# A change to a kernel

A Trainium2 kernel in raw Bass. Each change is traced through the code before it is run; then its result is given, and at the end why.

## The inputs

From the reference program:

~~~python
kernel_name = 'mk_adj_resnorm_d1_adj_r2_788ee5'
_drawn_inputs = setup_inputs
def setup_inputs(seed: int=0):
    np.random.seed(seed)
    _w = jnp.asarray
    def _rec_inputs():
        import jax
        import jax.numpy as jnp
        _gk = jax.random.key(seed)
        x = -0.0002422 + 1 * jax.random.normal(jax.random.fold_in(_gk, 1), (32, 256, 512), jnp.float32)
        _a = jax.random.bernoulli(jax.random.fold_in(_gk, 2), 0.0625, (32, 256, 256))
        adj = _a.astype(jnp.int32)
        return (x, adj)
    x, adj = _rec_inputs()
    def _L0_gnn_setup():
        import jax, jax.numpy as jnp
        import numpy as np
        IN_DIM = 512
        OUT_DIM = 512
        BATCH = 128
        NUM_OBJS = 100
        key = jax.random.key(seed)
        k1, k2, k3, k4, k5 = jax.random.split(key, 5)
        stdv = 1.0 / np.sqrt(OUT_DIM)
        feature = jax.random.normal(k1, (BATCH, NUM_OBJS, IN_DIM), dtype=jnp.float32)
        graph = jax.random.randint(k2, (BATCH, NUM_OBJS, NUM_OBJS), 0, 2, dtype=jnp.int32)
        weight = jax.random.uniform(k3, (IN_DIM, OUT_DIM), dtype=jnp.float32, minval=-stdv, maxval=stdv)
        wq = jax.random.uniform(k4, (IN_DIM, OUT_DIM), dtype=jnp.float32, minval=-stdv, maxval=stdv)
        wk = jax.random.uniform(k5, (IN_DIM, OUT_DIM), dtype=jnp.float32, minval=-stdv, maxval=stdv)
        return {'feature': feature, 'graph': graph, 'weight': weight, 'wq': wq, 'wk': wk}
    _L0_gnn_all = _L0_gnn_setup()
    _L0_gnn_in = {k: v for k, v in _L0_gnn_all.items() if k in ('weight', 'wq', 'wk')}
    del _L0_gnn_all
    return {'x': x, 'adj': adj, 'L0_gnn_weight': _L0_gnn_in['weight'], 'L0_gnn_wq': _L0_gnn_in['wq'], 'L0_gnn_wk': _L0_gnn_in['wk']}
def setup_inputs(seed=0):
    import zlib
    import numpy as np
    out = dict(_drawn_inputs(seed))
    spreads = {}
    factors = {}
    for name, (base, spread) in spreads.items():
        noise = np.random.default_rng([zlib.crc32(name.encode()), seed]).standard_normal(out[name].shape)
        drawn = base * np.exp(spread * noise) if base else spread * noise
        out[name] = jnp.asarray(drawn.astype(out[name].dtype))
    for name, factor in factors.items():
        out[name] = (out[name] * factor).astype(out[name].dtype)
    return out
~~~

## The kernel

This version passes the check below. Parts that the changes do not touch are left out, as marked.

~~~python
from contextlib import ExitStack
import concourse.bass as bass
from concourse import mybir
ALU = mybir.AluOpType
ACT = mybir.ActivationFunctionType
F32 = mybir.dt.float32
F32R = mybir.dt.float32r
I32 = mybir.dt.int32
P = 128
EPS = 1e-5
P1, P7, P6, P5, P2, P3, P4 = range(7)
HALVES = 14
DONE = {(P2, 0): 1, (P1, 0): 2, (P1, 1): 3, (P7, 0): 4, (P6, 0): 5, (P6, 1): 6, (P7, 1): 7, (P5, 0): 8,
        (P5, 1): 9, (P2, 1): 10, (P3, 0): 11, (P3, 1): 12, (P4, 0): 13, (P4, 1): 14}
COPIES = 6
SUMS = 3
A11, A12, A21, A22 = range(4)
A_ORDER = (A11, A21, A12, A22)
S1, S2, S3, S4 = range(4)
S_ORDER = (S3, S2, S1, S4)
B11, B12, B21, B22, T1, T2, T3, D4 = range(8)
W_ORDER = (T1, T3, T2, D4)
G_PLACE = {B11: 0, B21: 1, B22: 2, T1: 3, T2: 4, T3: 5, D4: 6}
def gnn_resnorm(nc: bass.Bass, x, x_t, adj_t, w, wq_t, wk_t, out):
    B, N, D = x.shape
    PAIRS = B // 2
    K = D // P
    M = N // P
    R = 2 * M
# ... lines 30 to 35 left out
    with ExitStack() as ctx:
        def sb(name, shape, dt=F32):
            return ctx.enter_context(nc.sbuf_tensor(name, shape, dt))
        def bank(name):
            return ctx.enter_context(nc.psum_tensor(name, [P, 2, N], F32))
        def sem(name):
            return ctx.enter_context(nc.semaphore(name))
# ... lines 43 to 46 left out
        xt = sb("xt", [P, 4, 2, N])
        xs = sb("xs", [P, 4, 2, N])
        a_hi = sb("a_hi", [P, 2, 4, 2, N], F32R)
        a_lo = sb("a_lo", [P, 2, 4, 2, N], F32R)
# ... lines 51 to 54 left out
        parts = sb("parts", [P, 6, 2, N])
# ... lines 56 to 60 left out
        p_hi = sb("p_hi", [P, R, N], F32R)
        p_lo = sb("p_lo", [P, R, N], F32R)
        squares = sb("squares", [P, D])
        g_hi = sb("g_hi", [P, 7, 2, N], F32R)
        g_lo = sb("g_lo", [P, 7, 2, N], F32R)
# ... lines 66 to 69 left out
        var_eps = sb("var_eps", [P, R])
        rstd = sb("rstd", [P, R])
        minus_half = sb("minus_half", [P, R])
        c1, c2, c3, c22, c11, c21 = (parts[:, i] for i in range(6))
        w_raw, wq_raw = xn[:, 1], xn[:, 0]
        wk_raw = parts[:, 0:4].rearrange("q k j n -> q k (j n)")
        g_raw = wk_raw
        wq_hi, wq_lo = t_hi, t_lo
        wk_hi, wk_lo = a_hi[:, 1], a_lo[:, 1]
        def raw_block(raw, b):
            h, j = b // 2, b % 2
            return raw[:, 2 * h:2 * h + 2, j * N:(j + 1) * N]
        def g_sum(b):
            return xn[:, 0, b - T1].rearrange("q (j n) -> q j n", j=2)
        def w_sum(b):
            return raw_block(w_raw, {T1: B11, T2: B22, T3: B12, D4: B21}[b])
        chain = ctx.enter_context(nc.psum_tensor("chain", [P, 2, 2, N], F32))
        bank_y, bank_z = bank("bank_y"), bank("bank_z")
        chain_t, chain_v = chain[:, :, 0], chain[:, :, 1]
# ... lines 89 to 91 left out
        g_bank = s_bank + o_bank
        x0_loaded = [sem(f"x0_loaded{k}") for k in range(4)]
        w_loaded = [sem(f"w_loaded{k}") for k in range(K)]
        wq_loaded, wk_loaded, xt_loaded = sem("wq_loaded"), sem("wk_loaded"), sem("xt_loaded")
        xn_loaded = [sem(f"xn_loaded{s}") for s in range(2)]
        adj_loaded = [sem(f"adj_loaded{s}") for s in range(2)]
        y_stored = [sem(f"y_stored{s}") for s in range(2)]
        w_hi_ready, w_lo_ready = sem("w_hi_ready"), sem("w_lo_ready")
        wt_summed, wt_hi_ready, wt_lo_ready = sem("wt_summed"), sem("wt_hi_ready"), sem("wt_lo_ready")
        qk_hi_ready, qk_lo_ready = sem("qk_hi_ready"), sem("qk_lo_ready")
        g_filled, g_copied, g_hi_ready, g_lo_ready = (
            sem("g_filled"), sem("g_copied"), sem("g_hi_ready"), sem("g_lo_ready"))
        gt_summed, gt_hi_ready, gt_lo_ready = sem("gt_summed"), sem("gt_hi_ready"), sem("gt_lo_ready")
        a_hi_ready, a_lo_ready = sem("a_hi_ready"), sem("a_lo_ready")
        x_summed, s_hi_ready, s_lo_ready = sem("x_summed"), sem("s_hi_ready"), sem("s_lo_ready")
        filled, copied, summed = sem("filled"), sem("copied"), sem("summed")
        t0_filled, t_hi_ready, t_lo_ready = sem("t0_filled"), sem("t_hi_ready"), sem("t_lo_ready")
        v0_filled, v_hi_ready, v_lo_ready = sem("v0_filled"), sem("v_hi_ready"), sem("v_lo_ready")
# ... lines 110 to 115 left out
        def t_matrix(p):
            return 2 * p - 2
        def v_matrix(p):
            return 2 * p - 1
        block = ctx.enter_context(nc.Block())
        @block.sync
        def _(sp):
            def load_xt(p, second=False):
                if not second:
                    sp.wait_ge(x_summed, 4 * p - 4)
                sp.wait_ge(a_lo_ready, 4 * p)
                sp.dma_start(xt[:], x_t[p].rearrange("q (u k n) -> q u k n", u=4, k=2)).then_inc(xt_loaded, 16)
            def load_adj(p, slot):
                sp.dma_start(adj[:, slot], adj_t[p].rearrange("q (r n) -> q r n", r=R)).then_inc(adj_loaded[slot], 16)
            def load_xn(p, slot):
                sp.dma_start(xn[:, slot], x_rows[p]).then_inc(xn_loaded[slot], 16)
            def step(p, slot, stored, more=2):
                if more >= 2:
                    load_xt(p + 2)
                    sp.wait_ge(masked, 2 * p + 2)
                    load_adj(p + 2, slot)
                sp.wait_ge(normed, R * p)
                sp.dma_start(out_rows[p - 1], xn[:, 1 - slot]).then_inc(y_stored[1 - slot], 16)
                if more >= 1:
                    sp.wait_ge(y_stored[1 - slot], 16 * stored)
                    load_xn(p + 1, 1 - slot)
            x0 = x_t[0].rearrange("q (u k n) -> q u k n", u=4, k=2)
            for k, u in enumerate(A_ORDER):
                sp.dma_start(xt[:, u], x0[:, u]).then_inc(x0_loaded[k], 16)
                sp.dma_start(w_raw[:, k], w_rows[:, k]).then_inc(w_loaded[k], 16)
            sp.dma_start(wq_raw, wq_rows).then_inc(wq_loaded, 16)
            sp.dma_start(wk_raw, wk_rows).then_inc(wk_loaded, 16)
            load_xt(1, second=True)
            load_adj(0, 0)
            load_adj(1, 1)
            sp.wait_ge(gt_lo_ready, 4)
            load_xn(0, 0)
            load_xt(2)
            sp.wait_ge(wt_lo_ready, 4)
            load_xn(1, 1)
            sp.wait_ge(masked, 2)
            load_adj(2, 0)
            step(1, 1, 1)
# ... lines 159 to 165 left out
            for r in range(R):
                sp.wait_ge(normed, R * (PAIRS - 1) + r + 1)
                sp.dma_start(out_rows[PAIRS - 1][:, r], xn[:, 1, r]).then_inc(y_stored[1], 16)
            sp.wait_ge(y_stored[0], 16 * (PAIRS // 2))
            sp.wait_ge(y_stored[1], 16 * (PAIRS // 2 - 1 + R))
        @block.tensor
        def _(pe):
            def add_chunk(dst, a, b, first, last, shared=False):
                nc.tensor.matmul(dst, a[0], b[0], start=first, stop=False, skip_group_check=shared)
                nc.tensor.matmul(dst, a[0], b[1], start=False, stop=False, skip_group_check=shared)
                return nc.tensor.matmul(dst, a[1], b[0], start=False, stop=last, skip_group_check=shared)
            LEFT = {P1: A11, P2: A12, P4: A22, P6: S2, P5: S1, P7: S3, P3: S4}
            RIGHT = {P1: B11, P2: B21, P4: D4, P6: T2, P5: T1, P7: T3, P3: B22}
            def opens(i, c):
                return i in (P1, P2) or (i, c) == (P7, 0)
            def closes(i):
                return i in (P2, P3, P4)
            def left_parts(i, slot):
                u = LEFT[i]
                if i in (P1, P2, P4):
                    return a_hi[:, slot, u], a_lo[:, slot, u]
                return s_hi[:, u], s_lo[:, u]
            def t_half(i, c, slot, to):
                xh, xl = left_parts(i, slot)
                b, cols = G_PLACE[RIGHT[i]], slice(c * P, (c + 1) * P)
                for k in range(2):
                    last = add_chunk(to[:, c], (g_hi[:, b, k, cols], g_lo[:, b, k, cols]),
                                     (xh[:, k], xl[:, k]), k == 0 and opens(i, c), k == 1 and closes(i), i != P2)
                last.then_inc(filled, 1)
            def v_half(i, c, slot, to):
                xh, xl = left_parts(i, slot)
                b, rows = RIGHT[i], slice(c * P, (c + 1) * P)
                for k in range(2):
                    last = add_chunk(to[:, c], (xh[:, k, rows], xl[:, k, rows]),
                                     (w_hi[:, b, k], w_lo[:, b, k]), k == 0 and opens(i, c), k == 1 and closes(i), i != P2)
                last.then_inc(filled, 1)
            def copy_taken(m, n):
                pe.wait_ge(copied, COPIES * m + n)
            def sum_taken(m, n):
                pe.wait_ge(summed, SUMS * m + n)
            def x_split(p, n):
                pe.wait_ge(a_lo_ready, 4 * p + n)
            def xs_split(p, n):
                pe.wait_ge(s_lo_ready, 4 * p - 4 + n)
            def fill_t(p, slot, first=False):
                m = t_matrix(p)
                if first:
                    pe.wait_ge(gt_lo_ready, 4)
                else:
                    sum_taken(m - 1, 2)
                x_split(p, 3)
                t_half(P2, 0, slot, bank_z)
                if not first:
                    pe.wait_ge(v_lo_ready, 4 * p - 1)
                t_half(P1, 0, slot, chain_t)
                t_half(P1, 1, slot, chain_t)
                if not first:
                    sum_taken(m - 1, 3)
                xs_split(p, 1)
                t_half(P7, 0, slot, bank_y)
# ... lines 226 to 245 left out
                t_half(P4, 1, slot, bank_y)
            def fill_v(p, slot, first=False):
                m = v_matrix(p)
                if first:
                    pe.wait_ge(wt_lo_ready, 4)
                v_half(P2, 0, slot, bank_z)
                v_half(P1, 0, slot, chain_v)
# ... lines 253 to 271 left out
            def v0_parts(r, k):
                a, rows = (r // M) * 2 + k // 2, slice(r % M * P, (r % M + 1) * P)
                b, kk = k // 2 * 2, k % 2
                return ((a_hi[:, 0, a, kk, rows], a_lo[:, 0, a, kk, rows]),
                        (w_hi[:, b:b + 2, kk], w_lo[:, b:b + 2, kk]))
            def fill_first_v():
                for k in range(K):
                    pe.wait_ge(w_hi_ready, k + 1)
                    for r in range(R - 1):
                        pe.wait_ge(a_hi_ready, 2 * (k // 2) + r // M + 1)
                        left, right = v0_parts(r, k)
                        nc.tensor.matmul(ring[r], left[0], right[0], start=(k == 0), stop=False)
                    pe.wait_ge(w_lo_ready, k + 1)
                    for r in range(R - 1):
                        pe.wait_ge(a_lo_ready, 2 * (k // 2) + r // M + 1)
                        left, right = v0_parts(r, k)
                        nc.tensor.matmul(ring[r], left[0], right[1], start=False, stop=False)
                        last = nc.tensor.matmul(ring[r], left[1], right[0], start=False, stop=(k == K - 1))
                        if k == K - 1:
                            last.then_inc(v0_filled, 1)
            def fill_last_of_first_v():
                for k in range(K):
                    left, right = v0_parts(R - 1, k)
                    last = add_chunk(o_bank[0][:], left, right, k == 0, k == K - 1)
                last.then_inc(v0_filled, 1)
            def g_chunk(j, k):
                half, cols = j // 2, slice(j % 2 * P, (j % 2 + 1) * P)
                return add_chunk(g_bank[j][:], (wq_hi[:, k, half, cols], wq_lo[:, k, half, cols]),
                                 (wk_hi[:, k], wk_lo[:, k]), k == 0, k == K - 1)
            def fill_g():
                for k in range(K):
                    pe.wait_ge(qk_lo_ready, 2 * k + 2)
                    for j in range(2):
                        last = g_chunk(j, k)
                        if k == K - 1:
                            last.then_inc(g_filled, 1)
                for j in range(2, K):
                    for k in range(K):
                        last = g_chunk(j, k)
                    last.then_inc(g_filled, 1)
            def g_parts(k, j):
                kk, cols = k % 2, slice(j % 2 * P, (j % 2 + 1) * P)
                if k < 2 and j >= 2:
                    return p_hi[:, kk, cols], p_lo[:, kk, cols]
                b = G_PLACE[k // 2 * 2 + j // 2]
                return g_hi[:, b, kk, cols], g_lo[:, b, kk, cols]
            def fill_first_t():
                for k in range(K):
                    pe.wait_ge(g_lo_ready, (2, 4, 5, 6)[k])
                    h, kk = k // 2, k % 2
                    for j in range(K):
                        if k == 0 and j < R - 1:
                            pe.wait_ge(v_lo_ready, j + 1)
                        last = add_chunk(ring[j], g_parts(k, j), (a_hi[:, 0, h::2, kk], a_lo[:, 0, h::2, kk]),
                                         k == 0, k == K - 1)
                        if k == K - 1:
                            last.then_inc(t0_filled, 1)
# ... lines 329 to 354 left out
            def step(p, slot, first=False):
                fill_t(p, slot, first)
                fill_o(p - 1, first)
                fill_s(p, slot)
                fill_v(p, slot, first)
# ... lines 360 to 372 left out
        def _(act):
            def split_a(p, slot, k):
                if k == 0:
                    act.wait_ge(xt_loaded, 16 * p)
                a = A_ORDER[k]
                nc.scalar.copy(a_hi[:, slot, a], xt[:, a]).then_inc(a_hi_ready, 1)
            def split_s(p, s, first=False):
                act.wait_ge(x_summed, 4 * p - 4 + s + 1)
                if not first:
                    used_by = {S3: P7, S2: P6, S1: P5, S4: P3}[s]
                    act.wait_ge(filled, HALVES * v_matrix(p - 1) + DONE[used_by, 1])
                nc.scalar.copy(s_hi[:, s], xs[:, s]).then_inc(s_hi_ready, 1)
            def copy_part(m, i, c, src, dst, reader, first=False):
                if not first:
                    act.wait_ge(summed, SUMS * (m - 1) + reader)
                act.wait_ge(filled, HALVES * m + DONE[i, c])
                nc.scalar.copy(dst[:, c], src[:, c]).then_inc(copied, 1)
            def copy_p1(m, src, first=False):
                copy_part(m, P1, 0, src, c1, 2, first)
                copy_part(m, P1, 1, src, c1, 2, first)
            def copy_p6(m, src, first=False):
                copy_part(m, P6, 0, src, c2, 3, first)
                copy_part(m, P6, 1, src, c2, 3, first)
            def copy_p5(m, src, first=False):
                copy_part(m, P5, 0, src, c3, 1, first)
                copy_part(m, P5, 1, src, c3, 1, first)
            def split_t(p, u):
                m = t_matrix(p)
                if u == A12:
                    act.wait_ge(filled, HALVES * m + DONE[P3, 1])
                    whole = chain_t
                else:
                    act.wait_ge(summed, SUMS * m + {A22: 1, A11: 2, A21: 3}[u])
                    whole = {A22: c22, A11: c11, A21: c21}[u]
                nc.scalar.copy(t_hi[:, u], whole).then_inc(t_hi_ready, 1)
            def split_v(p, u):
                m = v_matrix(p)
                if u == A12:
                    act.wait_ge(filled, HALVES * m + DONE[P3, 1])
                    whole = chain_v
                else:
                    act.wait_ge(summed, SUMS * m + {A22: 1, A11: 2, A21: 3}[u])
                    whole = {A22: c22, A11: c11, A21: c21}[u]
                g, j = u // 2, u % 2
                nc.scalar.copy(v_hi[:, M * g:M * g + M, j], whole).then_inc(v_hi_ready, 1)
            def exponent(p, r):
                act.wait_ge(max_ready, R * p + r + 1)
                nc.scalar.activation(soft[:, r], soft[:, r], ACT.Exp, bias=neg_max[:, r:r + 1],
                                     scale=-1.0, accum_out=exp_sum[:, r:r + 1]).then_inc(exp_ready, 1)
            def split_p(p, r):
                if r == 0:
                    act.wait_ge(inv_ready, p + 1)
                nc.scalar.activation(p_hi[:, r], soft[:, r], ACT.Copy,
                                     scale=inv_sum[:, r:r + 1]).then_inc(p_hi_ready, 1)
            def centred_squares(p, slot, r, by_tile=False):
                if by_tile:
                    act.wait_ge(mean_ready, p + 1 + r)
                elif r == 0:
                    act.wait_ge(mean_ready, p + 1)
                if by_tile or r > 0:
                    act.wait_ge(squared, R * p + r)
                nc.scalar.activation(squares[:], xn[:, slot, r], ACT.Square, bias=neg_mean[:, r:r + 1],
                                     accum_out=square_sum[:, r:r + 1]).then_inc(squared, 1)
            def step(p, slot, more=True, first=False):
                m = t_matrix(p)
                copy_p1(m, chain_t, first)
                split_p(p - 1, 0)
                copy_p6(m, chain_t, first)
                split_p(p - 1, 1)
                copy_p5(m, chain_t, first)
                split_p(p - 1, 2)
                act.wait_ge(s_filled, 2 * p)
                split_t(p, A22)
                split_p(p - 1, 3)
                split_t(p, A11)
                split_t(p, A12)
                if more:
                    split_a(p + 1, 1 - slot, 0)
                split_t(p, A21)
                if more:
                    for k in range(1, 4):
                        split_a(p + 1, 1 - slot, k)
                for r in range(R):
                    centred_squares(p - 1, 1 - slot, r)
                exponent(p, 0)
                exponent(p, 1)
                m = v_matrix(p)
                copy_p1(m, chain_v)
                exponent(p, 2)
                copy_p6(m, chain_v)
                exponent(p, 3)
                copy_p5(m, chain_v)
                if more:
                    split_s(p + 1, S3)
                    split_s(p + 1, S2)
                act.wait_ge(o_filled, R * p)
                split_v(p, A22)
                if more:
                    split_s(p + 1, S1)
                split_v(p, A11)
                split_v(p, A12)
                if more:
                    split_s(p + 1, S4)
                split_v(p, A21)
            def split_first_v(r):
                act.wait_ge(v0_filled, r + 1)
                nc.scalar.copy(v_hi[:, r], ring[r] if r < R - 1 else o_bank[0][:]).then_inc(v_hi_ready, 1)
            def split_g(j):
                act.wait_ge(g_filled, j + 1)
                if j < 2:
                    nc.scalar.mul(g_hi[:, G_PLACE[B11], j], g_bank[j][:, 0], -1.0).then_inc(g_hi_ready, 1)
                    nc.scalar.mul(p_hi[:, j], g_bank[j][:, 1], -1.0).then_inc(g_hi_ready, 1)
                else:
                    b = G_PLACE[B21]
                    nc.scalar.mul(g_hi[:, b:b + 2, j - 2], g_bank[j][:], -1.0).then_inc(g_hi_ready, 1)
                if j == 0:
                    act.wait_ge(qk_lo_ready, 2 * K)
                nc.scalar.mul(g_raw[:, j], g_bank[j][:].rearrange("q j n -> q (j n)"), -1.0).then_inc(g_copied, 1)
            def split_gt(b):
                act.wait_ge(gt_summed, b - T1 + 1)
                nc.scalar.copy(g_hi[:, G_PLACE[b]], g_sum(b)).then_inc(gt_hi_ready, 1)
            def split_wt(b):
                act.wait_ge(wt_summed, W_ORDER.index(b) + 1)
                nc.scalar.copy(w_hi[:, b], w_sum(b)).then_inc(wt_hi_ready, 1)
            def split_first_t(j):
                act.wait_ge(t0_filled, j + 1)
                nc.scalar.copy(t_hi[:, j // 2::2, j % 2], ring[j]).then_inc(t_hi_ready, 1)
            for k, u in enumerate(A_ORDER):
                act.wait_ge(x0_loaded[k], 16)
                nc.scalar.copy(a_hi[:, 0, u], xt[:, u]).then_inc(a_hi_ready, 1)
                act.wait_ge(w_loaded[k], 16)
                b = k // 2 * 2
                nc.scalar.copy(w_hi[:, b:b + 2, k % 2],
                               w_raw[:, k].rearrange("q (j n) -> q j n", j=2)).then_inc(w_hi_ready, 1)
            act.wait_ge(wq_loaded, 16)
            act.wait_ge(wk_loaded, 16)
            for k in range(K):
                nc.scalar.copy(wq_hi[:, k], wq_raw[:, k].rearrange("q (j n) -> q j n", j=2)).then_inc(qk_hi_ready, 1)
                nc.scalar.copy(wk_hi[:, k], wk_raw[:, k].rearrange("q (j n) -> q j n", j=2)).then_inc(qk_hi_ready, 1)
            for r in range(R - 1):
                split_first_v(r)
# ... lines 514 to 519 left out
            split_gt(T1)
            split_gt(T2)
            split_gt(T3)
            split_gt(D4)
            for j in range(K):
                split_first_t(j)
            for b in W_ORDER:
                split_wt(b)
            split_first_v(R - 1)
            for r in range(R):
                exponent(0, r)
            act.wait_ge(gt_summed, 4)
            act.wait_ge(g_lo_ready, 6)
            step(1, 1, first=True)
            step(2, 0)
            with act.Fori(1, PAIRS // 2 - 1) as i:
                step(2 * i + 1, 1)
                step(2 * i + 2, 0)
            step(PAIRS - 1, 1, more=False)
            for r in range(R):
                split_p(PAIRS - 1, r)
            for r in range(R):
                centred_squares(PAIRS - 1, 1, r, by_tile=True)
        @block.vector
        def _(dve):
            def rest(dst, whole, hi):
                return nc.vector.tensor_tensor(dst, whole, hi.bitcast(F32), ALU.subtract)
            def sum_c22(m):
                dve.wait_ge(copied, COPIES * m + 6)
                dve.wait_ge(filled, HALVES * m + DONE[P7, 1])
                nc.vector.tensor_tensor(c22, c3, bank_y[:], ALU.add).then_inc(summed, 1)
            def sum_c11(m):
                dve.wait_ge(copied, COPIES * m + 2)
                dve.wait_ge(filled, HALVES * m + DONE[P2, 1])
                nc.vector.tensor_tensor(c11, c1, bank_z[:], ALU.add).then_inc(summed, 1)
            def sum_c21(m):
                dve.wait_ge(copied, COPIES * m + 4)
                dve.wait_ge(filled, HALVES * m + DONE[P4, 1])
                nc.vector.tensor_tensor(c21, c2, bank_y[:], ALU.add).then_inc(summed, 1)
            AT = {A22: 1, A11: 2, A12: 3, A21: 4}
            def split_t(p, u):
                dve.wait_ge(t_hi_ready, 4 * p + AT[u])
                whole = {A22: c22, A11: c11, A12: chain_t, A21: c21}[u]
                rest(t_lo[:, u], whole, t_hi[:, u]).then_inc(t_lo_ready, 1)
            def split_v(p, u):
                dve.wait_ge(v_hi_ready, 4 * p + AT[u])
                whole = {A22: c22, A11: c11, A12: chain_v, A21: c21}[u]
                rows, j = slice(u // 2 * M, u // 2 * M + M), u % 2
                rest(v_lo[:, rows, j], whole, v_hi[:, rows, j]).then_inc(v_lo_ready, 1)
            def mask(p, slot, turn, g):
                if g == 0:
                    dve.wait_ge(adj_loaded[slot], 16 * turn + 16)
                dve.wait_ge(s_filled, 2 * p + g + 1)
                nc.vector.scalar_tensor_tensor(
                    out=soft[:, g * M:(g + 1) * M], in0=adj[:, slot, g * M:(g + 1) * M], scalar=0.0,
                    in1=s_bank[g][:], op0=ALU.not_equal, op1=ALU.mult).then_inc(masked, 1)
            def relu_max(p, r):
                dve.wait_ge(masked, 2 * p + r // M + 1)
                nc.vector.tensor_scalar(soft[:, r], soft[:, r], 0.0, None, ALU.min, ALU.min,
                                        accum_out=neg_max[:, r:r + 1]).then_inc(max_ready, 1)
            def invert(p):
                dve.wait_ge(exp_ready, R * p + R)
                nc.vector.reciprocal(inv_sum[:], exp_sum[:]).then_inc(inv_ready, 1)
            def split_p(p, r):
                if r == 0:
                    dve.wait_ge(inv_ready, p + 1)
                dve.wait_ge(p_hi_ready, R * p + r + 1)
                nc.vector.scalar_tensor_tensor(
                    out=p_lo[:, r], in0=soft[:, r], scalar=inv_sum[:, r:r + 1],
                    in1=p_hi[:, r].bitcast(F32), op0=ALU.mult, op1=ALU.subtract).then_inc(p_lo_ready, 1)
            def residual(p, slot, turn, r):
                if r == 0:
                    dve.wait_ge(xn_loaded[slot], 16 * turn + 16)
                dve.wait_ge(o_filled, R * p + r + 1)
                nc.vector.scalar_tensor_tensor(
                    out=xn[:, slot, r], in0=o_bank[r % 2][:].rearrange("q j n -> q (j n)"), scalar=1.0,
                    in1=xn[:, slot, r], op0=ALU.mult, op1=ALU.add,
                    accum_out=y_sum[:, r:r + 1]).then_inc(added, 1)
            def means(p):
                dve.wait_ge(added, R * p + R)
                nc.vector.tensor_scalar_mul(neg_mean[:], y_sum[:], -1.0 / D).then_inc(mean_ready, 1)
            def variances(p):
                dve.wait_ge(squared, R * p + R)
                nc.vector.tensor_scalar(var_eps[:], square_sum[:], 1.0 / D, EPS, ALU.mult,
                                        ALU.add).then_inc(var_ready, 1)
            def normalise(p, slot, r):
                if r == 0:
                    dve.wait_ge(rstd_ready, p + 1)
                nc.vector.tensor_scalar(xn[:, slot, r], xn[:, slot, r], neg_mean[:, r:r + 1], rstd[:, r:r + 1],
                                        ALU.add, ALU.mult).then_inc(normed, 1)
            def step(p, slot, turn):
                before = turn if slot == 1 else turn - 1
                m = t_matrix(p)
                split_p(p - 1, 0)
                split_p(p - 1, 1)
                sum_c22(m)
                split_p(p - 1, 2)
                sum_c11(m)
                split_t(p, A22)
                split_p(p - 1, 3)
                split_t(p, A11)
                split_t(p, A12)
                sum_c21(m)
                residual(p - 1, 1 - slot, before, 0)
                split_t(p, A21)
                for r in range(1, R):
                    residual(p - 1, 1 - slot, before, r)
                means(p - 1)
                mask(p, slot, turn, 0)
                relu_max(p, 0)
                relu_max(p, 1)
                variances(p - 1)
                mask(p, slot, turn, 1)
                relu_max(p, 2)
                relu_max(p, 3)
                for r in range(R):
                    normalise(p - 1, 1 - slot, r)
                m = v_matrix(p)
                invert(p)
                sum_c22(m)
                sum_c11(m)
                split_v(p, A22)
                split_v(p, A11)
                split_v(p, A12)
                sum_c21(m)
                split_v(p, A21)
            def split_first_v(r):
                dve.wait_ge(v_hi_ready, r + 1)
                rest(v_lo[:, r], ring[r] if r < R - 1 else o_bank[0][:], v_hi[:, r]).then_inc(v_lo_ready, 1)
            def split_g(j):
                dve.wait_ge(g_hi_ready, (2, 4, 5, 6)[j])
                dve.wait_ge(g_copied, j + 1)
                rows = g_raw[:, j].rearrange("q (j n) -> q j n", j=2)
                if j < 2:
                    b = G_PLACE[B11]
                    rest(g_lo[:, b, j], rows[:, 0], g_hi[:, b, j]).then_inc(g_lo_ready, 1)
                    rest(p_lo[:, j], rows[:, 1], p_hi[:, j]).then_inc(g_lo_ready, 1)
                else:
                    b = G_PLACE[B21]
                    rest(g_lo[:, b:b + 2, j - 2], rows, g_hi[:, b:b + 2, j - 2]).then_inc(g_lo_ready, 1)
            def sum_gt(b, left, right):
                nc.vector.tensor_tensor(g_sum(b), left, right, ALU.subtract).then_inc(gt_summed, 1)
            def split_gt(b):
                dve.wait_ge(gt_hi_ready, b - T1 + 1)
                rest(g_lo[:, G_PLACE[b]], g_sum(b), g_hi[:, G_PLACE[b]]).then_inc(gt_lo_ready, 1)
            def split_first_t(j):
                dve.wait_ge(t_hi_ready, j + 1)
                rest(t_lo[:, j // 2::2, j % 2], ring[j], t_hi[:, j // 2::2, j % 2]).then_inc(t_lo_ready, 1)
            for k, u in enumerate(A_ORDER):
                dve.wait_ge(a_hi_ready, k + 1)
                rest(a_lo[:, 0, u], xt[:, u], a_hi[:, 0, u]).then_inc(a_lo_ready, 1)
                dve.wait_ge(w_hi_ready, k + 1)
                b = k // 2 * 2
                rest(w_lo[:, b:b + 2, k % 2], w_raw[:, k].rearrange("q (j n) -> q j n", j=2),
                     w_hi[:, b:b + 2, k % 2]).then_inc(w_lo_ready, 1)
            for k in range(K):
                dve.wait_ge(qk_hi_ready, 2 * k + 2)
                rest(wq_lo[:, k], wq_raw[:, k].rearrange("q (j n) -> q j n", j=2),
                     wq_hi[:, k]).then_inc(qk_lo_ready, 1)
                rest(wk_lo[:, k], wk_raw[:, k].rearrange("q (j n) -> q j n", j=2), wk_hi[:, k]).then_inc(qk_lo_ready, 1)
            for r in range(R - 1):
                split_first_v(r)
            for j in range(K):
                split_g(j)
            dve.wait_ge(qk_lo_ready, 2 * K)
            sum_gt(T1, raw_block(g_raw, B12), raw_block(g_raw, B11))
            dve.wait_ge(gt_summed, 1)
            sum_gt(T2, raw_block(g_raw, B22), g_sum(T1))
            sum_gt(T3, raw_block(g_raw, B22), raw_block(g_raw, B12))
            dve.wait_ge(gt_summed, 2)
            sum_gt(D4, raw_block(g_raw, B21), g_sum(T2))
            for b in (T1, T2, T3, D4):
                split_gt(b)
            for j in range(K):
                split_first_t(j)
            split_first_v(R - 1)
            for g in range(2):
# ... lines 697 to 699 left out
            invert(0)
            step(1, 1, 0)
            step(2, 0, 1)
            with dve.Fori(1, PAIRS // 2 - 1) as i:
                step(2 * i + 1, 1, i)
                step(2 * i + 2, 0, i + 1)
            step(PAIRS - 1, 1, PAIRS // 2 - 1)
            for r in range(R):
                split_p(PAIRS - 1, r)
            def mean_of(r):
                dve.wait_ge(added, R * (PAIRS - 1) + r + 1)
                nc.vector.tensor_scalar_mul(neg_mean[:, r:r + 1], y_sum[:, r:r + 1],
                                            -1.0 / D).then_inc(mean_ready, 1)
            def variance_of(r):
                dve.wait_ge(squared, R * (PAIRS - 1) + r + 1)
                nc.vector.tensor_scalar(var_eps[:, r:r + 1], square_sum[:, r:r + 1], 1.0 / D, EPS, ALU.mult,
                                        ALU.add).then_inc(var_ready, 1)
            def normalise_last(r):
                dve.wait_ge(rstd_ready, PAIRS + r)
                nc.vector.tensor_scalar(xn[:, 1, r], xn[:, 1, r], neg_mean[:, r:r + 1], rstd[:, r:r + 1],
                                        ALU.add, ALU.mult).then_inc(normed, 1)
            for r in range(R):
                residual(PAIRS - 1, 1, PAIRS // 2 - 1, r)
# ... lines 723 to 731 left out
        def _(pool):
            def sum_x(p, first=False):
                pool.wait_ge(xt_loaded, 16 * p)
                if not first:
                    pool.wait_ge(s_lo_ready, 4 * p - 4)
                nc.gpsimd.tensor_tensor(xs[:, S1], xt[:, A21], xt[:, A22], ALU.add).then_inc(x_summed, 1)
                pool.wait_ge(x_summed, 4 * p - 3)
                nc.gpsimd.tensor_tensor(xs[:, S2], xs[:, S1], xt[:, A11], ALU.subtract).then_inc(x_summed, 1)
                nc.gpsimd.tensor_tensor(xs[:, S3], xt[:, A11], xt[:, A21], ALU.subtract).then_inc(x_summed, 1)
                pool.wait_ge(x_summed, 4 * p - 2)
                nc.gpsimd.tensor_tensor(xs[:, S4], xt[:, A12], xs[:, S2], ALU.subtract).then_inc(x_summed, 1)
            def split_a(p, slot):
                for k, a in enumerate(A_ORDER):
                    pool.wait_ge(a_hi_ready, 4 * p + k + 1)
                    nc.gpsimd.tensor_tensor(a_lo[:, slot, a], xt[:, a], a_hi[:, slot, a].bitcast(F32),
                                            ALU.subtract).then_inc(a_lo_ready, 1)
            def split_s(p):
                for k, s in enumerate(S_ORDER):
                    pool.wait_ge(s_hi_ready, 4 * p - 4 + k + 1)
                    nc.gpsimd.tensor_tensor(s_lo[:, s], xs[:, s], s_hi[:, s].bitcast(F32),
                                            ALU.subtract).then_inc(s_lo_ready, 1)
            def reciprocal_root(p):
                pool.wait_ge(var_ready, p + 1)
                nc.gpsimd.tensor_tensor(rstd[:], var_eps[:], minus_half[:], ALU.pow).then_inc(rstd_ready, 1)
            def step(p, slot):
                sum_x(p + 1)
                split_a(p + 1, 1 - slot)
                reciprocal_root(p - 1)
                split_s(p + 1)
            nc.gpsimd.memset(minus_half[:], -0.5).then_inc(half_ready, 1)
            pool.wait_ge(half_ready, 1)
            pool.wait_ge(qk_lo_ready, 2 * K)
            sum_x(1, first=True)
            nc.gpsimd.tensor_tensor(w_sum(T1), raw_block(w_raw, B12), raw_block(w_raw, B11),
                                    ALU.subtract).then_inc(wt_summed, 1)
            pool.wait_ge(wt_summed, 1)
            nc.gpsimd.tensor_tensor(w_sum(T3), raw_block(w_raw, B22), raw_block(w_raw, B12),
                                    ALU.subtract).then_inc(wt_summed, 1)
            nc.gpsimd.tensor_tensor(w_sum(T2), raw_block(w_raw, B22), w_sum(T1), ALU.subtract).then_inc(wt_summed, 1)
            pool.wait_ge(wt_summed, 3)
            nc.gpsimd.tensor_tensor(w_sum(D4), raw_block(w_raw, B21), w_sum(T2), ALU.subtract).then_inc(wt_summed, 1)
            split_a(1, 1)
            split_s(1)
            for k, b in enumerate(W_ORDER):
                pool.wait_ge(wt_hi_ready, k + 1)
                nc.gpsimd.tensor_tensor(w_lo[:, b], w_sum(b), w_hi[:, b].bitcast(F32),
                                        ALU.subtract).then_inc(wt_lo_ready, 1)
            step(1, 1)
            step(2, 0)
# ... lines 781 to 784 left out
            for r in range(R):
                pool.wait_ge(var_ready, PAIRS + r)
                nc.gpsimd.tensor_tensor(rstd[:, r:r + 1], var_eps[:, r:r + 1], minus_half[:, r:r + 1],
                                        ALU.pow).then_inc(rstd_ready, 1)
def kernel(x, adj, L0_gnn_weight, L0_gnn_wq, L0_gnn_wk):
# ... lines 790 to 793 left out
    B, N, D = x.shape
# ... lines 795 to 805 left out
    args = [nc.dram_tensor(f"in_{name}", a.shape, mybir.dt.from_np(a.dtype), kind="ExternalInput").ap()
            for name, a in arrays.items()]
    out = nc.dram_tensor("out", x.shape, F32, kind="ExternalOutput").ap()
# ... lines 809 to 812 left out
~~~

## The check

Each version is built for the chip and then run in the instruction-level simulator with its race detector on. The run must end, and the outputs must be finite and agree with the reference within bounds. A version can fail by a data race, a semaphore race, a deadlock, NaN or inf, wrong values, a read of memory that it has not written, or a refusal by the build. The simulator fills memory that was never written with NaN and refuses most reads of bytes that still belong to an earlier tile. The race detector takes semaphore waits and drains, with what follows from them, as order. Queue order serves between TensorE's matmuls and transposes, except in the row-tile case below; on another engine it does not order a compute instruction's write after an earlier compute instruction's read, whatever the distance. It also counts as data races, when nothing orders them, two engines on one PSUM bank and 32-partition quadrant, reads included; two matmuls from different row tiles of one tiling mode into one bank and quadrant; and two Pool instructions in which different Q7 cores both read or both write the same 16 partitions, the cores being counted from each operand's start partition. A wait on an engine's compute instruction covers its earlier compute instructions. Most reads of SBUF or PSUM bytes last written under another tensor's name are refused, padding included.

## Change 1, to the kernel above

~~~diff
--- before.py
+++ after.py
@@ -73,12 +73,14 @@
         c1, c2, c3, c22, c11, c21 = (parts[:, i] for i in range(6))
         w_raw, wq_raw = xn[:, 1], xn[:, 0]
         wk_raw = parts[:, 0:4].rearrange("q k j n -> q k (j n)")
-        g_raw = wk_raw
         wq_hi, wq_lo = t_hi, t_lo
         wk_hi, wk_lo = a_hi[:, 1], a_lo[:, 1]
         def raw_block(raw, b):
             h, j = b // 2, b % 2
             return raw[:, 2 * h:2 * h + 2, j * N:(j + 1) * N]
+        b12 = parts[:, 0]
+        def quarter(x, k):
+            return x[:, k // 2::2, k % 2]
         def g_sum(b):
             return xn[:, 0, b - T1].rearrange("q (j n) -> q j n", j=2)
         def w_sum(b):
@@ -99,8 +101,8 @@
         w_hi_ready, w_lo_ready = sem("w_hi_ready"), sem("w_lo_ready")
         wt_summed, wt_hi_ready, wt_lo_ready = sem("wt_summed"), sem("wt_hi_ready"), sem("wt_lo_ready")
         qk_hi_ready, qk_lo_ready = sem("qk_hi_ready"), sem("qk_lo_ready")
-        g_filled, g_copied, g_hi_ready, g_lo_ready = (
-            sem("g_filled"), sem("g_copied"), sem("g_hi_ready"), sem("g_lo_ready"))
+        g_filled, g_hi_ready, g_lo_ready = sem("g_filled"), sem("g_hi_ready"), sem("g_lo_ready")
+        b12_copied = sem("b12_copied")
         gt_summed, gt_hi_ready, gt_lo_ready = sem("gt_summed"), sem("gt_hi_ready"), sem("gt_lo_ready")
         a_hi_ready, a_lo_ready = sem("a_hi_ready"), sem("a_lo_ready")
         x_summed, s_hi_ready, s_lo_ready = sem("x_summed"), sem("s_hi_ready"), sem("s_lo_ready")
@@ -140,8 +142,8 @@
                     sp.wait_ge(y_stored[1 - slot], 16 * stored)
                     load_xn(p + 1, 1 - slot)
             x0 = x_t[0].rearrange("q (u k n) -> q u k n", u=4, k=2)
-            for k, u in enumerate(A_ORDER):
-                sp.dma_start(xt[:, u], x0[:, u]).then_inc(x0_loaded[k], 16)
+            for k in range(K):
+                sp.dma_start(quarter(xt, k), quarter(x0, k)).then_inc(x0_loaded[k], 16)
                 sp.dma_start(w_raw[:, k], w_rows[:, k]).then_inc(w_loaded[k], 16)
             sp.dma_start(wq_raw, wq_rows).then_inc(wq_loaded, 16)
             sp.dma_start(wk_raw, wk_rows).then_inc(wk_loaded, 16)
@@ -216,7 +218,7 @@
                 x_split(p, 3)
                 t_half(P2, 0, slot, bank_z)
                 if not first:
-                    pe.wait_ge(v_lo_ready, 4 * p - 1)
+                    pe.wait_ge(v_lo_ready, 4 * p - 2)
                 t_half(P1, 0, slot, chain_t)
                 t_half(P1, 1, slot, chain_t)
                 if not first:
@@ -276,20 +278,21 @@
                         (w_hi[:, b:b + 2, kk], w_lo[:, b:b + 2, kk]))
             def fill_first_v():
                 for k in range(K):
+                    pe.wait_ge(a_hi_ready, k + 1)
                     pe.wait_ge(w_hi_ready, k + 1)
                     for r in range(R - 1):
-                        pe.wait_ge(a_hi_ready, 2 * (k // 2) + r // M + 1)
                         left, right = v0_parts(r, k)
                         nc.tensor.matmul(ring[r], left[0], right[0], start=(k == 0), stop=False)
+                    pe.wait_ge(a_lo_ready, k + 1)
                     pe.wait_ge(w_lo_ready, k + 1)
                     for r in range(R - 1):
-                        pe.wait_ge(a_lo_ready, 2 * (k // 2) + r // M + 1)
                         left, right = v0_parts(r, k)
                         nc.tensor.matmul(ring[r], left[0], right[1], start=False, stop=False)
                         last = nc.tensor.matmul(ring[r], left[1], right[0], start=False, stop=(k == K - 1))
                         if k == K - 1:
                             last.then_inc(v0_filled, 1)
             def fill_last_of_first_v():
+                pe.wait_ge(gt_summed, 8)
                 for k in range(K):
                     left, right = v0_parts(R - 1, k)
                     last = add_chunk(o_bank[0][:], left, right, k == 0, k == K - 1)
@@ -465,12 +468,18 @@
                 if more:
                     split_s(p + 1, S3)
                     split_s(p + 1, S2)
+                else:
+                    split_p(p, 0)
+                    split_p(p, 1)
                 act.wait_ge(o_filled, R * p)
                 split_v(p, A22)
                 if more:
                     split_s(p + 1, S1)
+                else:
+                    split_p(p, 2)
+                    split_p(p, 3)
+                split_v(p, A12)
                 split_v(p, A11)
-                split_v(p, A12)
                 if more:
                     split_s(p + 1, S4)
                 split_v(p, A21)
@@ -482,14 +491,14 @@
                 if j < 2:
                     nc.scalar.mul(g_hi[:, G_PLACE[B11], j], g_bank[j][:, 0], -1.0).then_inc(g_hi_ready, 1)
                     nc.scalar.mul(p_hi[:, j], g_bank[j][:, 1], -1.0).then_inc(g_hi_ready, 1)
+                    if j == 0:
+                        act.wait_ge(qk_lo_ready, 2 * K)
+                    nc.scalar.mul(b12[:, j], g_bank[j][:, 1], -1.0).then_inc(b12_copied, 1)
                 else:
                     b = G_PLACE[B21]
                     nc.scalar.mul(g_hi[:, b:b + 2, j - 2], g_bank[j][:], -1.0).then_inc(g_hi_ready, 1)
-                if j == 0:
-                    act.wait_ge(qk_lo_ready, 2 * K)
-                nc.scalar.mul(g_raw[:, j], g_bank[j][:].rearrange("q j n -> q (j n)"), -1.0).then_inc(g_copied, 1)
             def split_gt(b):
-                act.wait_ge(gt_summed, b - T1 + 1)
+                act.wait_ge(gt_summed, 2 * (b - T1) + 2)
                 nc.scalar.copy(g_hi[:, G_PLACE[b]], g_sum(b)).then_inc(gt_hi_ready, 1)
             def split_wt(b):
                 act.wait_ge(wt_summed, W_ORDER.index(b) + 1)
@@ -497,9 +506,9 @@
             def split_first_t(j):
                 act.wait_ge(t0_filled, j + 1)
                 nc.scalar.copy(t_hi[:, j // 2::2, j % 2], ring[j]).then_inc(t_hi_ready, 1)
-            for k, u in enumerate(A_ORDER):
+            for k in range(K):
                 act.wait_ge(x0_loaded[k], 16)
-                nc.scalar.copy(a_hi[:, 0, u], xt[:, u]).then_inc(a_hi_ready, 1)
+                nc.scalar.copy(quarter(a_hi[:, 0], k), quarter(xt, k)).then_inc(a_hi_ready, 1)
                 act.wait_ge(w_loaded[k], 16)
                 b = k // 2 * 2
                 nc.scalar.copy(w_hi[:, b:b + 2, k % 2],
@@ -523,21 +532,18 @@
             split_gt(D4)
             for j in range(K):
                 split_first_t(j)
+            split_first_v(R - 1)
             for b in W_ORDER:
                 split_wt(b)
-            split_first_v(R - 1)
             for r in range(R):
                 exponent(0, r)
-            act.wait_ge(gt_summed, 4)
-            act.wait_ge(g_lo_ready, 6)
+            act.wait_ge(gt_summed, 8)
             step(1, 1, first=True)
             step(2, 0)
             with act.Fori(1, PAIRS // 2 - 1) as i:
                 step(2 * i + 1, 1)
                 step(2 * i + 2, 0)
             step(PAIRS - 1, 1, more=False)
-            for r in range(R):
-                split_p(PAIRS - 1, r)
             for r in range(R):
                 centred_squares(PAIRS - 1, 1, r, by_tile=True)
         @block.vector
@@ -556,13 +562,13 @@
                 dve.wait_ge(copied, COPIES * m + 4)
                 dve.wait_ge(filled, HALVES * m + DONE[P4, 1])
                 nc.vector.tensor_tensor(c21, c2, bank_y[:], ALU.add).then_inc(summed, 1)
-            AT = {A22: 1, A11: 2, A12: 3, A21: 4}
+            T_AT, V_AT = {A22: 1, A11: 2, A12: 3, A21: 4}, {A22: 1, A12: 2, A11: 3, A21: 4}
             def split_t(p, u):
-                dve.wait_ge(t_hi_ready, 4 * p + AT[u])
+                dve.wait_ge(t_hi_ready, 4 * p + T_AT[u])
                 whole = {A22: c22, A11: c11, A12: chain_t, A21: c21}[u]
                 rest(t_lo[:, u], whole, t_hi[:, u]).then_inc(t_lo_ready, 1)
             def split_v(p, u):
-                dve.wait_ge(v_hi_ready, 4 * p + AT[u])
+                dve.wait_ge(v_hi_ready, 4 * p + V_AT[u])
                 whole = {A22: c22, A11: c11, A12: chain_v, A21: c21}[u]
                 rows, j = slice(u // 2 * M, u // 2 * M + M), u % 2
                 rest(v_lo[:, rows, j], whole, v_hi[:, rows, j]).then_inc(v_lo_ready, 1)
@@ -607,13 +613,14 @@
                     dve.wait_ge(rstd_ready, p + 1)
                 nc.vector.tensor_scalar(xn[:, slot, r], xn[:, slot, r], neg_mean[:, r:r + 1], rstd[:, r:r + 1],
                                         ALU.add, ALU.mult).then_inc(normed, 1)
-            def step(p, slot, turn):
+            def step(p, slot, turn, more=True):
                 before = turn if slot == 1 else turn - 1
                 m = t_matrix(p)
                 split_p(p - 1, 0)
                 split_p(p - 1, 1)
                 sum_c22(m)
                 split_p(p - 1, 2)
+                dve.wait_ge(v_lo_ready, 4 * p)
                 sum_c11(m)
                 split_t(p, A22)
                 split_p(p - 1, 3)
@@ -638,36 +645,53 @@
                 invert(p)
                 sum_c22(m)
                 sum_c11(m)
+                if not more:
+                    split_p(p, 0)
+                    split_p(p, 1)
                 split_v(p, A22)
-                split_v(p, A11)
                 split_v(p, A12)
                 sum_c21(m)
+                split_v(p, A11)
+                if not more:
+                    split_p(p, 2)
+                    split_p(p, 3)
                 split_v(p, A21)
             def split_first_v(r):
                 dve.wait_ge(v_hi_ready, r + 1)
                 rest(v_lo[:, r], ring[r] if r < R - 1 else o_bank[0][:], v_hi[:, r]).then_inc(v_lo_ready, 1)
             def split_g(j):
+                def rest_of(dst, rows, hi):
+                    nc.vector.scalar_tensor_tensor(out=dst, in0=rows, scalar=-1.0, in1=hi.bitcast(F32), op0=ALU.mult,
+                                                   op1=ALU.subtract).then_inc(g_lo_ready, 1)
                 dve.wait_ge(g_hi_ready, (2, 4, 5, 6)[j])
-                dve.wait_ge(g_copied, j + 1)
-                rows = g_raw[:, j].rearrange("q (j n) -> q j n", j=2)
                 if j < 2:
+                    dve.wait_ge(b12_copied, j + 1)
                     b = G_PLACE[B11]
-                    rest(g_lo[:, b, j], rows[:, 0], g_hi[:, b, j]).then_inc(g_lo_ready, 1)
-                    rest(p_lo[:, j], rows[:, 1], p_hi[:, j]).then_inc(g_lo_ready, 1)
+                    rest_of(g_lo[:, b, j], g_bank[j][:, 0], g_hi[:, b, j])
+                    rest_of(p_lo[:, j], g_bank[j][:, 1], p_hi[:, j])
                 else:
                     b = G_PLACE[B21]
-                    rest(g_lo[:, b:b + 2, j - 2], rows, g_hi[:, b:b + 2, j - 2]).then_inc(g_lo_ready, 1)
-            def sum_gt(b, left, right):
-                nc.vector.tensor_tensor(g_sum(b), left, right, ALU.subtract).then_inc(gt_summed, 1)
+                    rest_of(g_lo[:, b:b + 2, j - 2], g_bank[j][:], g_hi[:, b:b + 2, j - 2])
+            def sum_gt(b, k):
+                dst = g_sum(b)[:, k]
+                if b == T1:
+                    dve.wait_ge(b12_copied, k + 1)
+                    nc.vector.tensor_tensor(dst, g_bank[k][:, 0], b12[:, k], ALU.add).then_inc(gt_summed, 1)
+                else:
+                    if b != T3:
+                        dve.wait_ge(gt_summed, (1 if b == T2 else 3) + k)
+                    block, less = {T2: (1, g_sum(T1)), T3: (1, b12), D4: (0, g_sum(T2))}[b]
+                    nc.vector.scalar_tensor_tensor(out=dst, in0=g_bank[2 + k][:, block], scalar=-1.0, in1=less[:, k],
+                                                   op0=ALU.mult, op1=ALU.subtract).then_inc(gt_summed, 1)
             def split_gt(b):
                 dve.wait_ge(gt_hi_ready, b - T1 + 1)
                 rest(g_lo[:, G_PLACE[b]], g_sum(b), g_hi[:, G_PLACE[b]]).then_inc(gt_lo_ready, 1)
             def split_first_t(j):
                 dve.wait_ge(t_hi_ready, j + 1)
                 rest(t_lo[:, j // 2::2, j % 2], ring[j], t_hi[:, j // 2::2, j % 2]).then_inc(t_lo_ready, 1)
-            for k, u in enumerate(A_ORDER):
+            for k in range(K):
                 dve.wait_ge(a_hi_ready, k + 1)
-                rest(a_lo[:, 0, u], xt[:, u], a_hi[:, 0, u]).then_inc(a_lo_ready, 1)
+                rest(quarter(a_lo[:, 0], k), quarter(xt, k), quarter(a_hi[:, 0], k)).then_inc(a_lo_ready, 1)
                 dve.wait_ge(w_hi_ready, k + 1)
                 b = k // 2 * 2
                 rest(w_lo[:, b:b + 2, k % 2], w_raw[:, k].rearrange("q (j n) -> q j n", j=2),
@@ -679,15 +703,15 @@
                 rest(wk_lo[:, k], wk_raw[:, k].rearrange("q (j n) -> q j n", j=2), wk_hi[:, k]).then_inc(qk_lo_ready, 1)
             for r in range(R - 1):
                 split_first_v(r)
-            for j in range(K):
+            dve.wait_ge(qk_lo_ready, 2 * K)
+            for j in range(M):
                 split_g(j)
-            dve.wait_ge(qk_lo_ready, 2 * K)
-            sum_gt(T1, raw_block(g_raw, B12), raw_block(g_raw, B11))
-            dve.wait_ge(gt_summed, 1)
-            sum_gt(T2, raw_block(g_raw, B22), g_sum(T1))
-            sum_gt(T3, raw_block(g_raw, B22), raw_block(g_raw, B12))
-            dve.wait_ge(gt_summed, 2)
-            sum_gt(D4, raw_block(g_raw, B21), g_sum(T2))
+                sum_gt(T1, j)
+            for j in range(M, K):
+                split_g(j)
+            for b in (T2, T3, D4):
+                for k in range(M):
+                    sum_gt(b, k)
             for b in (T1, T2, T3, D4):
                 split_gt(b)
             for j in range(K):
@@ -703,9 +727,7 @@
             with dve.Fori(1, PAIRS // 2 - 1) as i:
                 step(2 * i + 1, 1, i)
                 step(2 * i + 2, 0, i + 1)
-            step(PAIRS - 1, 1, PAIRS // 2 - 1)
-            for r in range(R):
-                split_p(PAIRS - 1, r)
+            step(PAIRS - 1, 1, PAIRS // 2 - 1, more=False)
             def mean_of(r):
                 dve.wait_ge(added, R * (PAIRS - 1) + r + 1)
                 nc.vector.tensor_scalar_mul(neg_mean[:, r:r + 1], y_sum[:, r:r + 1],
@@ -762,6 +784,8 @@
             pool.wait_ge(half_ready, 1)
             pool.wait_ge(qk_lo_ready, 2 * K)
             sum_x(1, first=True)
+            split_a(1, 1)
+            split_s(1)
             nc.gpsimd.tensor_tensor(w_sum(T1), raw_block(w_raw, B12), raw_block(w_raw, B11),
                                     ALU.subtract).then_inc(wt_summed, 1)
             pool.wait_ge(wt_summed, 1)
@@ -770,8 +794,6 @@
             nc.gpsimd.tensor_tensor(w_sum(T2), raw_block(w_raw, B22), w_sum(T1), ALU.subtract).then_inc(wt_summed, 1)
             pool.wait_ge(wt_summed, 3)
             nc.gpsimd.tensor_tensor(w_sum(D4), raw_block(w_raw, B21), w_sum(T2), ALU.subtract).then_inc(wt_summed, 1)
-            split_a(1, 1)
-            split_s(1)
             for k, b in enumerate(W_ORDER):
                 pool.wait_ge(wt_hi_ready, k + 1)
                 nc.gpsimd.tensor_tensor(w_lo[:, b], w_sum(b), w_hi[:, b].bitcast(F32),
~~~

### Trace

1. The diff, hunk by hunk:
- `g_raw` goes; `b12 = parts[:, 0]` and `quarter(x, k)` come.
- `g_copied` becomes `b12_copied`.
- SP loads pair 0 of `xt` by quarter.
- `fill_t` waits `v_lo_ready` 4p-2 instead of 4p-1.
- `fill_first_v` waits k+1 on `a_hi_ready`/`a_lo_ready`; `fill_last_of_first_v` waits `gt_summed` 8.
- ACT: `split_v` order A22, A12, A11, A21; the last step holds `split_p(p, *)`; `split_g` writes only `b12` raw; `split_gt` counts are doubled; `split_first_v(R - 1)` precedes `split_wt`; the `g_lo_ready` wait goes.
- DVE: `T_AT`/`V_AT`; a wait `v_lo_ready` 4p before `sum_c11`; `split_v(A11)` after `sum_c21`; `split_g` and `sum_gt` read PSUM.
- Pool: `split_a(1, 1)` and `split_s(1)` precede the w sums.

2. Does quarter k hold what the k-th matmuls read? `x[:, k // 2::2, k % 2]` gives blocks k//2 and k//2+2 at half k%2. `v0_parts` uses `a = (r // M) * 2 + k // 2` and `kk = k % 2`: for k=0 blocks 0 and 2, half 0; for k=3 blocks 1 and 3, half 1. These match, so counts k+1 suffice on both semaphores. All four quarters cover `xt`; `load_xt(1, second=True)` waits `a_lo_ready` 4, which follows both ACT's and DVE's reads.

3. G values. The banks hold -G. `raw_block` puts B12 in banks 0 and 1 block 1, B21 in banks 2 and 3 block 0, and B22 in banks 2 and 3 block 1. T1 = B12 - B11 = `b12` + bank[k][:, 0]: the code adds. T2 = -bank[2+k][:, 1] - T1, T3 = -bank[2+k][:, 1] - b12, D4 = -bank[2+k][:, 0] - T2: blocks 1, 1, 0 as written. `rest_of` gives -bank - hi, which is correct. Each instruction has one PSUM input, and the Trainium skill's page on PSUM allows a VectorE instruction at most one.

4. Counts of `gt_summed`: T1 gives 1, 2; T2 gives 3, 4; T3 gives 5, 6; D4 gives 7, 8. T2 at k waits 1+k, which is T1 at k; D4 waits 3+k, which is T2 at k. `split_gt` waits 2, 4, 6, 8 for T1, T2, T3, D4. `g_lo_ready` still totals 2, 4, 5, 6.

5. Can ACT and DVE meet on a G bank? For j<2 ACT reads bank j three times, the last incrementing `b12_copied`; DVE waits `b12_copied` j+1. For j>=2 ACT reads once, with `g_hi_ready` 5 or 6, and DVE waits for it. No later ACT read of that bank occurs before the DVE sums.

6. Can PE overwrite G early, now that the sums read PSUM? `o_bank[0]` is `g_bank[2]` if `s_bank` has two members, as `s_bank[g]` for two g suggests; `gt_summed` 8 covers the sums, the DVE splits before them and, through `g_hi_ready`, ACT. For `s_bank`, `fill_s` is left out; its data needs T, and `t_lo_ready` comes from DVE behind all `sum_gt`. The call order on PE is partly left out. With the old order `split_first_v(R - 1)` came after all `split_g`, so `fill_last_of_first_v` has to follow `fill_g`; a wait for sums that need only `fill_g` then closes no cycle.

7. Aliases. `b12` lies over `wk_raw`: ACT waits `qk_lo_ready` 2K before the first write. `g_sum` lies over `wq_raw`: DVE waits the same count before any sum, and it covers ACT through `qk_hi_ready`. `copy_p1` later writes `parts[:, 0]` behind ACT's `gt_summed` 8. Dropping `g_lo_ready` 6 costs nothing, since splits no longer read `parts`. `load_xn(0, 0)` waits `gt_lo_ready` 4, after every `g_sum` read.

8. `fill_t` at 4p-2. `chain` is two 2 KiB banks, each holding half of `chain_t` and half of `chain_v`, so P1 must follow the A12 reads of `chain_v`. Pair p-1 counts from 4(p-1); A12 is now second, giving 4p-2 (p=2: 6; p=15: 58). ACT's read precedes through `v_hi_ready`. This closes.

9. What did 4p-1 also guarantee? It put `split_v(p-1, A11)` before the next writes of c11. Now `sum_c22(m)` waits filled DONE[P7, 1], after P1 on PE, hence after A22's read. c11 and c21 are guarded by the new `dve.wait_ge(v_lo_ready, 4 * p)`, in front of both sums. For p=1 that is 4, all from `split_first_v` on DVE earlier; for later p all come from the previous step. No hang.

10. Does the new `split_v` order cycle? ACT waits for P3 (12) before c11 (DONE[P2, 1] = 10); DVE did `sum_c11` before any `split_v`. `sum_c21` waits for copies 4 and P4, then A11. ACT never needs `sum_c21` before A11's copy. `fill_o` is left out; if it waits in part, the first three of the four are the same set in either order.

11. Last step, p=15. ACT's `split_p(p, 0)` writes `p_hi` ahead of `act.wait_ge(o_filled, R * p)`: can `fill_o(p-1)` still be reading? It waits `inv_ready` p+1, given by `invert(p)`, and DVE had waited `o_filled` R(p-1)+4 = R*p in `residual` first. ACT's chain copies also wait on `filled` from `fill_v`, after `fill_o` on PE. `p_lo` follows the same residuals. DVE's split 0 and 1 need only ACT copies that sit before ACT's A22 wait; `inv_ready` needs four exponents, all before ACT's first split. No cycle. The removed tail loops are replaced once each, so counts to 4·16 stay.

12. Pool. `split_a(1, 1)` and `split_s(1)` need ACT's pair-1 splits, in lines left out before `split_gt`; nothing printed there needs `wt_summed`, and `split_wt` comes later. xs stays until `sum_x(2)` waits `s_lo_ready` 4. The w sums keep their mutual waits and still follow `qk_lo_ready` 2K.

13. ACT's earlier `split_first_v(R - 1)` needs `v0_filled` 4, which has no dependence on `wt`; `split_wt` needs only Pool. DVE reaches its own after `split_first_t`, as before.

14. No fault found. The riskiest access is the next c11 write after the delayed `split_v(A11)`, closed by `dve.wait_ge(v_lo_ready, 4 * p)`; next is the early `p_hi` write, closed by `inv_ready`. Unseen PE order leaves some doubt. The forecast is a pass.

Verdict before the run: it passes the check (chance of passing: 86 in 100).

### Result

The version passed the check. It also gave the right result on a Trainium2 chip.

## Why change 1 passed

A near version failed with a data race:

~~~text
PsumBankConflict: PSUM bank conflict (core 0): DVE READ(s_bank0) and the earlier Activation READ(s_bank0) both use PSUM bank 4, partitions 0-31, and nothing orders them: the earlier instruction is Activation instruction #22 and engine DVE is only synchronized with Activation instructions through #21.
Prior Instruction I-2014 : ACT Activation wait:S[qk_lo_ready]>=8 out=[dt.float32@parts_set:[[3072, 128], [1, 256]]] in=[dt.float32@s_bank0_set+256:[[512, 128], [1, 256]], 0, -1, 0] func=ActivationFunctionType.Identity  update:S[b12_copied]++1
[cut]
~~~

From that version to this one:

~~~diff
--- before.py
+++ after.py
@@ -621,4 +621,5 @@
                 sum_c22(m)
                 split_p(p - 1, 2)
+                dve.wait_ge(v_lo_ready, 4 * p)
                 sum_c11(m)
                 split_t(p, A22)
@@ -665,4 +666,5 @@
                 dve.wait_ge(g_hi_ready, (2, 4, 5, 6)[j])
                 if j < 2:
+                    dve.wait_ge(b12_copied, j + 1)
                     b = G_PLACE[B11]
                     rest_of(g_lo[:, b, j], g_bank[j][:, 0], g_hi[:, b, j])
~~~

The easiest place to break was the rewritten G split. After the change DVE's `split_g` reads `g_bank[j]` in PSUM directly, while ACT still reads the same bank. For j < 2 ACT issues three multiplies on bank j: into `g_hi`, into `p_hi`, then into `b12`. Only the first two increment `g_hi_ready`, so `dve.wait_ge(g_hi_ready, (2, 4, 5, 6)[j])` leaves the third uncovered. `dve.wait_ge(b12_copied, j + 1)` in front of both `rest_of` calls covers it.

The near version lacked that line. Its message names the pair's ACT side as I-2014, an Activation read of `s_bank0` that writes `parts` and updates `b12_copied`, which is the `b12` copy. ACT's instruction #22 was unordered, and DVE was synchronized only through #21. That fits the `p_hi` multiply as #21. The DVE side is a read of the same bank 4, likely the first `rest_of`, the first DVE read of that bank after the `g_hi_ready` wait; the printed part of the message does not show the DVE instruction.

The deciding rule is the check's own, reads included. The Trainium skill's page on PSUM agrees: ScalarE and VectorE reads of one bank and quadrant at once raise a collision. For j >= 2 the one ACT read of the bank itself gives the awaited `g_hi_ready`.

The trace in hindsight. Step 5 decided it: it counted ACT's three reads of bank j and closed them with `b12_copied` j+1, exactly the wait whose absence the near version's message shows. Step 14 ranked a later c11 write as riskiest; the message names another access, so the run shows nothing on that ranking. Step 6 rested on left-out lines (the number of `s_bank` members, PE's call order and `fill_s`), step 10 on `fill_o`, and step 12 on ACT's unprinted pair-1 splits. The pass settles that no race or deadlock was detected there in this run, and the chip gave the right result. It does not reveal the unprinted lines.

To carry over. When a change makes a second engine read a PSUM bank directly instead of an SBUF copy, list every read of that bank by the first engine that comes before it, and check that the second engine is ordered after the last of them (a wait on it, or on a later compute instruction of that engine, covers them all), not only after an earlier one.
